# A change to a kernel

A Trainium2 kernel in raw Bass. Each change is traced through the code before it is run; then its result is given, and at the end why.

## The inputs

The reference program's inputs, by name, type and shape:

~~~text
L0_attn_x: float32 [2, 1024, 128]
L0_attn_Wq: float32 [128, 128]
L0_attn_bq: float32 [128]
L0_attn_Wk: float32 [128, 128]
L0_attn_bk: float32 [128]
L0_attn_Wv: float32 [128, 128]
L0_attn_bv: float32 [128]
L0_ffn_router_w: float32 [8, 128]
L0_ffn_w1: float32 [8, 128, 512]
L0_ffn_b1: float32 [8, 512]
L0_ffn_w2: float32 [8, 512, 128]
L0_ffn_b2: float32 [8, 128]
L0_c: float32 [2, 128]
L0_wmod: float32 [128, 768]
L1_attn_Wq: float32 [128, 1024]
L1_attn_Wk: float32 [128, 1024]
L1_attn_Wv: float32 [128, 1024]
L1_attn_Wo: float32 [1024, 128]
L1_attn_rel_emb: float32 [32, 16]
L1_ffn_wi: float32 [512, 128]
L1_ffn_bi: float32 [512]
L1_ffn_wo: float32 [128, 512]
L1_ffn_bo: float32 [128]
L1_ffn_lora_A: float32 [8, 16, 128]
L1_ffn_lora_B: float32 [8, 512, 16]
L1_ffn_gate_w: float32 [8, 128]
L1_ffn_gate_b: float32 [8]
L1_c: float32 [2, 128]
L1_wmod: float32 [128, 768]
~~~

## The kernel

This version passes the check below. Parts that the changes do not touch are left out, as marked.

~~~python
from contextlib import ExitStack
import numpy as np
import concourse.bass as bass
from concourse import mybir
F32 = mybir.dt.float32
F32R = mybir.dt.float32r
BF16 = mybir.dt.bfloat16
U32 = mybir.dt.uint32
I32 = mybir.dt.int32
ALU = mybir.AluOpType
ACT = mybir.ActivationFunctionType
AX = mybir.AxisListType
P = 128
B, S, D = 2, 1024, 128
TB = S // P
NT = B * TB
E = 8
F = 512
FC = F // P
N = B * S
CAP = -(-3 * N // (2 * E))
CT = CAP // P
# ... lines 23 to 27 left out
QK_SCALE = float(D) ** -0.5
# ... lines 29 to 49 left out
def build(nc, rel_hot, L0_attn_x, L0_attn_Wq, L0_attn_bq, L0_attn_Wk, L0_attn_bk, L0_attn_Wv, L0_attn_bv,
# ... lines 51 to 54 left out
    with ExitStack() as ctx:
# ... lines 56 to 60 left out
        slots_in = nc.dram_tensor("slots_in", (E * CAP + N, D), F32, kind="Internal").ap()
        slots_out = nc.dram_tensor("slots_out", (E * CAP, D), F32, kind="Internal").ap()
        bias_vec = nc.dram_tensor("bias_vec", (H, VEC), F32, kind="Internal")
        x = sb("x", [P, NT, D])
        with nc.sbuf_tensor("rows_mod", [P, NT, D], F32) as rows_mod:
            pass
        masked = sb("masked", [P, 2, 2, 512], F32R)
        with nc.sbuf_tensor("arena", [P, 8 * N], F32) as arena:
# ... lines 69 to 73 left out
        hT = sb("hT", [P, N])
        ident = sb("ident", [P, P])
        mod = sb("mod", [P, 2, B, 4, D])
        modc = sb("modc", [P, 2, 4, B])
        bst = sb("bst", [P, NT, 6])
        mv = sb("mv", [P, NT, 2])
        cols = sb("cols", [P, ROWS])
        probs = sb("probs", [P, 2, S])
        raw_qk = sb("raw_qk", [P, 2, CK])
        wo_out = sb("wo_out", [P, 2, 2, 2, D])
        with nc.sbuf_tensor("first", [P, 4, S], F32) as first:
            pass
        qk0 = sb("qk0", [P, 4, S], F32R)
        with nc.sbuf_tensor("probsT", [P, 2, 2, TB, P], F32) as probsT:
            pass
        qk1 = sb("qk1", [P, 4, S], F32R)
        qk = (qk0, qk1)
        V1 = sb("V1", [P, 2, TB, P])
        wpair = sb("wpair", [P, 2, 3, P])
        lowrank = sb("lowrank", [P, 2, 512], F32R)
        strips = sb("strips", [P, 2, 2, STRIP])
        Rsb = sb("Rsb", [P, 1, P])
        nmax = sb("nmax", [P, 2 * RING])
        rsum = sb("rsum", [P, 2, 8])
        rinv = sb("rinv", [P, 2, 8])
        woall = sb("woall", [P, PAIRS, D])
        wog = sb("wog", [P, B, PAIRS, D])
        st = sb("st", [P, 8, NT])
        iota8 = st[:, 1, 0:E]
        def part(region, at, n):
# ... lines 104 to 110 stand in the diff
        before = part(arena, 15876, 64).bitcast(BF16)
        ones = part(arena, 15940, 64).bitcast(BF16)
        hot1b = part(arena, 16004, 68).bitcast(BF16).rearrange("p (t e) -> p t e", e=E)
        slot_s = part(arena, 16072, NT).bitcast(U32)
        slot_g = part(arena, 16088, NT).bitcast(U32)
        iota_n = part(arena, 16104, NT)
        iota_c = part(arena, 16120, E)
        base_b = part(arena, 16128, E // 2).bitcast(BF16)
        flat = strips[:, :, :, :].rearrange("p a h n -> p (a h n)")
        q0T, k0T = part(flat, 0, N), part(flat, N, N)
        v0 = part(flat, 2 * N, N).rearrange("p (t d) -> p t d", t=NT)
        w0raw = part(flat, 3 * N, 384).rearrange("p (w d) -> p w d", w=3)
        w0T = part(flat, 3 * N + 384, 384).rearrange("p (w d) -> p w d", w=3)
        bvb = part(flat, 3 * N + 768, D)
        w0v = part(flat, 3 * N + 896, B * D).rearrange("p (b d) -> p b d", b=B)
        bvg = part(flat, 3 * N + 1152, B * D).rearrange("p (b d) -> p b d", b=B)
        raw = part(flat, 0, 13 * P).rearrange("p (w d) -> p w d", w=13)
        wT = part(flat, 13 * P, 13 * P).rearrange("p (w d) -> p w d", w=13)
        bob = part(flat, 26 * P, D)
        wo_gated = woall[:, :, :].rearrange("p (b c) d -> p b c d", b=B)
# ... lines 131 to 136 stand in the diff
        tmp = probsT[:, :, :, :, :].rearrange("p a h k q -> p (a h k) q")
        tmp1 = tmp[:, 0:NT, :]
# ... lines 139 to 145 stand in the diff
        routers = (rt, V1[:, 0, 1:7, :].rearrange("p a (t e) -> p a t e", e=E))
        rows = V1[0:ROWS, 1, 0, :]
        vec_sb = arena[0:H, 8192:8192 + VEC]
        hot_sb = arena[32:32 + BUCKETS, 8192:8192 + VEC]
        rel_sb = arena[32:32 + BUCKETS, 8192 + VEC:8192 + VEC + H]
        zero_rows = part(arena, 11264, E * CAP)
        SC = [ps("SC0", 2 * 512), ps("SC1", 2 * 512)]
        PTW = ps("PT", 2 * 512)
        PT = [PTW[:, 0:512], PTW[:, 512:1024]]
        CX = ps("CX", 512)
        MI = ps("MI", 512)
        CX0 = [CX[:, 0:P], MI[:, 0:P]]
        four = [PT[0], PT[1], CX[:, :], MI[:, :]]
        vec_banks = [PT[0], SC[0][:, 0:512], PT[1], SC[1][:, 0:512]]
        four_sc = [SC[0][:, 0:512], SC[0][:, 512:1024], SC[1][:, 0:512], SC[1][:, 512:1024]]
        sems = {}
        def ev(name):
            if name not in sems:
                sems[name] = ctx.enter_context(nc.semaphore("s_" + name))
            return sems[name]
# ... lines 166 to 168 left out
        def y_bank(k, t):
            return (MI if k == 3 and t >= 2 else CX)[:, t * P:(t + 1) * P]
# ... lines 171 to 185 left out
        fill_banks = [PT[0], PT[1], four_sc[3], CX[:, :], MI[:, :], four_sc[1],
                      PT[1], four_sc[1], four_sc[3], four_sc[2], PT[1], four_sc[1]]
        order0 = list(range(TB)) + list(range(NT - 1, TB - 1, -1))
# ... lines 189 to 196 left out
        def load_weights(sp, p):
            for n, w in enumerate((L1_attn_Wq, L1_attn_Wk, L1_attn_Wv)):
# ... lines 199 to 209 left out
        chunk_at = {(u - 1) * TB + i: (u, c) for u in range(1, UNITS) for c, i in enumerate(slots_of(u))}
# ... lines 211 to 221 left out
        def rows_bank(n, k):
            if n == 3 and k >= 2:
                return (MI[:, :], PT[1])[k - 2]
            if n == 2 and k >= 2:
                return MI[:, :]
            if n == 0:
                return four_sc[(0, 1, 1, 3)[k]]
            if n == 1:
                return four_sc[(3, 1, 0, 2)[k]]
            return four_sc[k]
        def chunk_bank(u, c):
            return four[c % 4] if u == 0 else MI[:, :]
        def act_chunk(act, u, c):
            kind, q = chunk_of(u, c)
            act.wait_ge(ev("proj_full"), 2 * (6 * u + c + 1))
            if kind == "v":
                if u >= 2:
                    act.wait_ge(ev("pv_done"), 4 * (u - 1))
                act.copy(V1[:, u % 2, 4 * q:4 * q + 4, :].rearrange("p t d -> p (t d)"), chunk_bank(u, c)).then_inc(ev("high_out"), 1)
# ... lines 241 to 248 left out
        def dve_chunk(dve, u, c):
# ... lines 250 to 254 left out
            dve.scalar_tensor_tensor(out=qk[u % 2][:, k + 1, q * CK:(q + 1) * CK], in0=chunk_bank(u, c),
                                     scalar=-1.0 if kind == "q" else 1.0,
                                     in1=qk[u % 2][:, k, q * CK:(q + 1) * CK].bitcast(F32),
                                     op0=ALU.mult, op1=ALU.subtract).then_inc(ev("low_out"), 1)
        def pool_chunk(pool, u, c):
# ... lines 260 to 269 left out
            pool.tensor_tensor(qk[u % 2][:, k + 1, at], raw_qk[:, c % 2, :], qk[u % 2][:, k, at].bitcast(F32),
                               ALU.subtract).then_inc(ev("low_out"), 1)
        def pe_chunk(pe, u, c):
# ... lines 273 to 279 left out
            bank = chunk_bank(u, c)
# ... lines 281 to 288 left out
            rhs = hT[:, b * S + q * CK:b * S + (q + 1) * CK]
            if kind == "q":
                rhs = bass.AP(hT, b * S + S - 1 - q * CK, [[N, P], [-1, CK]])
            for t in range(4 if kind == "v" else 1):
                for r in range(2):
                    mine = slice(r * DK, (r + 1) * DK)
                    if kind == "v":
                        at = b * S + (4 * q + t) * P + r * DK
                        ins = pe.matmul(bank[mine, t * P:(t + 1) * P], hT[:, at:at + DK], wpair[:, p % 2, 2, :], start=True, stop=True)
                    else:
                        ins = pe.matmul(bank[mine, :], wpair[:, p % 2, "qk".index(kind), mine], rhs, start=True, stop=True)
                    if t == 3 or kind != "v":
                        ins.then_inc(ev("proj_full"), 1)
        def pe_scores(pe, n):
# ... lines 303 to 311 left out
            for k in range(2):
                for m, (qp, kp) in enumerate(((0, 2), (0, 3), (1, 2))):
# ... lines 314 to 319 left out
        def pe_turn(pe, n, hd):
# ... lines 321 to 330 left out
            for t in range(TB):
                for r in range(2):
                    mine = slice(r * DK, r * DK + DK)
                    ins = pe.transpose(PT[r][:, t * DK:(t + 1) * DK], soft[mine, n % RING, hd, t * P:(t + 1) * P],
# ... lines 335 to 337 left out
        def pe_values(pe, g, half):
# ... lines 339 to 346 left out
            for t in range(4 * half, 4 * half + 4):
                for hd in range(2):
                    ins = pe.matmul(CX[hd * DK:(hd + 1) * DK, 0:2 * P], V1[:, vb, t, hd * DK:(hd + 1) * DK],
# ... lines 350 to 352 left out
        def pe_wo(pe, g):
# ... lines 354 to 361 left out
            for t in range(2):
                for hd in range(2):
                    mine = slice(hd * DK, hd * DK + DK)
                    dst = CX[:, (2 + t) * P:(3 + t) * P] if hd == 0 else MI[:, t * P:(t + 1) * P]
# ... lines 366 to 369 left out
        def pe_weights(pe, j):
# ... lines 371 to 377 left out
            for w in range(4 * j, min(4 * j + 4, 13)):
                ins = pe.transpose(MI[:, (w % 4) * P:(w % 4 + 1) * P], raw[:, w, :], ident[:, :])
# ... lines 380 to 401 left out
        def act_turned(act, n):
# ... lines 403 to 405 left out
            act.copy(turned_out(n, 0), turned_in(0)).then_inc(ev("ptA_out"), 1)
        def act_turned_half(act, n):
# ... lines 408 to 410 left out
            act.copy(turned_out(n, 1)[:, 1, :, :], PT[1][:, :].rearrange("p (t q) -> p t q", t=TB)).then_inc(ev("ptB_half"), 1)
# ... lines 412 to 418 left out
        def act_ctx(act, g):
# ... lines 420 to 423 left out
            act.copy(ctxs[:, g % 4, :], CX[:, 0:2 * P]).then_inc(ev("ctx_out"), 1)
        def act_slot(act, n):
# ... lines 426 to 432 left out
            elif what == "turn":
                act.wait_ge(ev("ffn_turned"), a + 1)
                w = min(4, 13 - 4 * a)
                act.copy(wT[:, 4 * a:4 * a + w, :].rearrange("p w d -> p (w d)"), MI[:, 0:w * P]).then_inc(ev("wT_ready"), 1)
# ... lines 437 to 452 left out
        def dve_turned(dve, n):
# ... lines 454 to 456 left out
            dve.tensor_copy(turned_out(n, 1)[:, 0, :, :], PT[0][:, :].rearrange("p (t q) -> p t q", t=TB)).then_inc(ev("ptB_out"), 1)
        def dve_wo(dve, g):
# ... lines 459 to 461 left out
            for hd, bank in ((1, MI[:, 0:2 * P]), (0, CX[:, 2 * P:4 * P])):
                dve.wait_ge(ev("woA_full" if hd == 0 else "woB_full"), g + 1)
                dve.tensor_tensor(wo_out[:, g % 2, hd, :, :], bank.rearrange("p (t d) -> p t d", d=D),
                                  bc_rows(rinv[:, hd, 2 * g % 8:2 * g % 8 + 2], D),
                                  ALU.mult).then_inc(ev("woA_out" if hd == 0 else "woB_out"), 1)
        def dve_slot(dve, n):
# ... lines 468 to 478 left out
            if n == TILES - 2:
                dve.wait_ge(ev("inverse_ready"), 3)
                for t in range(TB):
                    ins = dve.tensor_scalar(h[:, t, :], x[:, t, :], mv[:, t, 0:1], st[:, 5, t:t + 1], ALU.subtract, ALU.mult)
# ... lines 483 to 502 left out
        def _(sp):
            sp.dma_start(x[:, tiles(0), :], L0_attn_x[0].rearrange("(t p) d -> p t d", p=P)).then_inc(ev("ld_x0"), 16)
            sp.dma_start(rows[C_B1:C_B1 + 32, :], L0_ffn_b1.rearrange("e (c f) -> (e c) f", c=FC)).then_inc(ev("ld_rows"), 16)
            sp.dma_start(rows[C_BQ:C_BQ + 1, :], L0_attn_bq.unsqueeze(0)).then_inc(ev("ld_rows"), 16)
            sp.dma_start(rows[C_BK:C_BK + 1, :], L0_attn_bk.unsqueeze(0)).then_inc(ev("ld_rows"), 16)
            sp.dma_start(rows[C_BI:C_BI + FC, :], L1_ffn_bi.rearrange("(c f) -> c f", c=FC)).then_inc(ev("ld_rows"), 16)
# ... lines 509 to 512 left out
            for n, w in enumerate((L0_attn_Wq, L0_attn_Wk, L0_attn_Wv)):
# ... lines 514 to 516 left out
            sp.dma_start(bvb, L0_attn_bv.unsqueeze(0).to_broadcast([P, D])).then_inc(ev("ld_bv"), 16)
# ... lines 518 to 521 left out
            sp.dma_start(w1, L0_ffn_w1.rearrange("e d f -> d e f")).then_inc(ev("ld_w1"), 16)
            sp.dma_start(w2, L0_ffn_w2.rearrange("e (c f) d -> f e c d", c=FC)).then_inc(ev("ld_w2"), 16)
            sp.dma_start(b2b, L0_ffn_b2.unsqueeze(0).to_broadcast([P, E, D])).then_inc(ev("ld_b2"), 16)
            sp.wait_ge(ev("zeros"), 1)
            sp.dma_start(slots_in[0:E * CAP, :].rearrange("(p r) d -> p (r d)", p=P), zero_rows).then_inc(ev("slots_zeroed"), 16)
            load_weights(sp, 0)
            sp.wait_ge(ev("vec_ready"), 4)
            sp.dma_start(bias_vec.ap(), vec_sb).then_inc(ev("vec_stored"), 16)
            sp.wait_ge(ev("vec_stored"), 16)
            sp.wait_ge(ev("scattered"), 16 * NT)
            for e in range(E):
                sp.dma_start(slot_rows[:, e * CT:(e + 1) * CT, :],
                             slots_in[e * CAP:(e + 1) * CAP, :].rearrange("(t p) d -> p t d", p=P)).then_inc(ev("slots_loaded%d" % e), 16)
            sp.wait_ge(ev("pv0"), NT)
            sp.wait_ge(ev("scores0"), NT)
            load_strips(sp, 0)
            load_strips(sp, 1)
            for e in range(E):
                sp.wait_ge(ev("expert_out"), e + 1)
                sp.dma_start(slots_out[e * CAP:(e + 1) * CAP, :].rearrange("(t p) d -> p t d", p=P),
# ... lines 542 to 549 left out
            sp.dma_start(raw[:, WI:WI + FC, :], L1_ffn_wi.rearrange("(c p) d -> p c d", p=P)).then_inc(ev("ld_ffn"), 16)
            sp.dma_start(raw[:, LA, :], L1_ffn_lora_A.rearrange("e r d -> (e r) d")).then_inc(ev("ld_ffn"), 16)
            sp.dma_start(raw[:, WO:WO + FC, :], L1_ffn_wo.rearrange("d (c f) -> d c f", c=FC)).then_inc(ev("ld_ffn"), 16)
            for c in range(FC):
                sp.dma_start(raw[:, LB + c, :].rearrange("f (e r) -> f e r", e=E),
                             L1_ffn_lora_B[:, c * P:(c + 1) * P, :].rearrange("e f r -> f e r")).then_inc(ev("ld_ffn"), 16)
            sp.dma_start(bob, L1_ffn_bo.unsqueeze(0).to_broadcast([P, D])).then_inc(ev("ld_ffn"), 16)
# ... lines 557 to 565 left out
        def _(pool):
# ... lines 567 to 574 left out
            link(pool.memset(mask0, 0.0))
            pool.affine_select(out=mask0[:, S - P:S], in_=mask0[:, S - P:S], compare_op=ALU.is_ge, fill=FAR, base=0,
# ... lines 577 to 584 left out
            pool.iota(iota_n, [[P, NT]], base=E * CAP, channel_multiplier=1,
                      allow_small_or_imprecise_dtypes=True).then_inc(ev("consts"), 1)
            pool.iota(iota_c, [[CAP, E]], base=0, channel_multiplier=0,
                      allow_small_or_imprecise_dtypes=True).then_inc(ev("consts"), 1)
            pool.memset(zero_rows, 0.0).then_inc(ev("zeros"), 1)
            def gate(layer, m, scratch):
                g = mod[:, layer, :, m, :]
                up, down, pos = [scratch[:, 2 * k:2 * k + 2, :] for k in range(3)]
                pool.tensor_scalar(pos, g, 0.0, None, ALU.is_ge)
                pool.tensor_scalar(up, g, 0.25, None, ALU.max)
                link(pool.tensor_scalar(down, g, -0.25, None, ALU.min))
                link(pool.tensor_tensor(up, up, down, ALU.subtract))
                link(pool.tensor_tensor(up, up, pos, ALU.mult))
                link(pool.tensor_tensor(g, up, down, ALU.add))
# ... lines 599 to 606 left out
                    ins = pool.tensor_tensor(y, y, t, ALU.mult)
                    if k < 2:
                        link(ins)
                ins.then_inc(ev("inverse_ready"), 1)
            def scatter(b):
                pool.wait_ge(ev("slot_numbers"), b + 1)
                for t in range(b * TB, b * TB + TB):
                    pool.indirect_dma_start(slots_in, bass.IndirectOffsetOnAxis(ap=slot_s[:, t:t + 1], axis=0),
                                            rows_mod[:, t, :], None).then_inc(ev("scattered"), 16)
            pool.wait_ge(ev("mod_copied"), 2)
            gate(0, 0, rows_mod)
            pool.wait_ge(ev("w0T_ready"), 1)
            pool.wait_ge(ev("ld_bv"), 16)
            pool.tensor_tensor(w0v, bc_tiles(w0T[:, 2, :], B), mod[:, 0, :, 0, :], ALU.mult)
            pool.tensor_tensor(bvg, bc_tiles(bvb, B), mod[:, 0, :, 0, :], ALU.mult).then_inc(ev("gate0_folded"), 1)
            gate(0, 3, rows_mod)
            link(pool.tensor_scalar(mod[:, 0, :, 2, :], mod[:, 0, :, 2, :], 1.0, None, ALU.add))
            pool.sem_inc(ev("mod0_ready"), 1)
            pool.wait_ge(ev("var_ready"), batches_until(1, 0))
            inverse_roots(tiles(0))
# ... lines 627 to 642 stand in the diff
                for t in range(b * TB, b * TB + TB):
                    pool.indirect_dma_start(tmp1[:, t, :], None, slots_out,
                                            bass.IndirectOffsetOnAxis(ap=slot_g[:, t:t + 1], axis=0)).then_inc(ev(gathered_sem(t)), 16)
            gather(0)
            pool.wait_ge(ev("h_ready"), 10)
            gather(1)
            for q in (2, 3):
                rows_in = tmp1[:, quarter(q), :]
                pool.wait_ge(ev("gathered%d" % q), 16 * 4)
                link(pool.tensor_tensor(rows_in, rows_in, bc_rows(st[:, 7, quarter(q)], D), ALU.mult))
                link(pool.tensor_tensor(rows_in, rows_in, bc_tiles(mod[:, 0, 1, 3, :], 4), ALU.mult))
                pool.tensor_tensor(x[:, quarter(q), :], x[:, quarter(q), :], rows_in, ALU.add).then_inc(ev("x_gathered"), 1)
            pool.wait_ge(ev("var_ready"), batches_until(2, 1))
            inverse_roots(tiles(1))
            def split_weights(w):
                pool.wait_ge(ev("wT_ready"), (1, 4)[w])
                full = wT[:, (WI, LB)[w]:(WI, LB)[w] + FC, :].rearrange("p c d -> p (c d)")
                link(pool.tensor_copy(w_parts[:, w, 0, :], full))
                pool.tensor_tensor(w_parts[:, w, 1, :], full, w_parts[:, w, 0, :].bitcast(F32),
                                   ALU.subtract).then_inc(ev("ffn_w_split"), 1)
            def split_rows(k):
                pool.wait_ge(ev("hT_ready"), 12 + k + 1)
                at = slice(k * 512, (k + 1) * 512)
                link(pool.tensor_copy(h_ffn[0][:, at], hT[:, at]))
                pool.tensor_tensor(h_ffn[1][:, at], hT[:, at], h_ffn[0][:, at].bitcast(F32),
                                   ALU.subtract).then_inc(ev("ffn_h_split"), 1)
            def gate_weights():
                pool.wait_ge(ev("wT_ready"), 3)
                for b in range(B):
# ... lines 672 to 674 left out
                    pool.tensor_tensor(wo_gated[:, b, :, :], wT[:, WO:WO + FC, :], bc_tiles(g, FC), ALU.mult).then_inc(ev("wo_gated"), 1)
# ... lines 676 to 692 left out
        def _(act):
            act.wait_ge(ev("rows_turned"), 1)
            act.copy(cols[:, 0:NROWS], MI[:, 0:NROWS]).then_inc(ev("cols_ready"), 1)
# ... lines 696 to 698 left out
            act.copy(w0T.rearrange("p w d -> p (w d)"), SC[0][:, 0:384]).then_inc(ev("w0T_ready"), 1)
            def norm_out(n, batches=(0, 1), halves=(0, 1)):
# ... lines 701 to 705 left out
                for k in [2 * b + half for b in batches for half in halves]:
                    act.wait_ge(ev("h_turned"), 4 * n + k + 1)
                    dst = hT[:, k * 512:(k + 1) * 512]
                    if n == 2:
                        dst = bass.AP(hT, reversed_block(k) * 512 + 511, [[N, P], [-1, 512]])
# ... lines 711 to 713 left out
            def mod_out(layer):
                for b in range(B):
                    act.wait_ge(ev("mod_full"), 2 * layer + b + 1)
                    act.copy(mod[:, layer, b, :, :].rearrange("p m d -> p (m d)"),
                             four_sc[(2, 3, 1, 3)[2 * layer + b]]).then_inc(ev("mod_copied"), 1)
            def fills_out(b):
                for f, (kind, fb, half) in enumerate(fills0):
# ... lines 721 to 734 left out
            def turned0(j):
                act.wait_ge(ev("pt0_full"), j + 1)
                if j >= 4:
                    act.wait_ge(ev("pv0"), j - 3)
                at = (j % 4) * TB
                act.copy(tmp[:, at:at + width0(j) // P, :].rearrange("p k q -> p (k q)"),
# ... lines 741 to 750 left out
            exp0(3)
            turned0(1)
            turned0(2)
            norm_out(0, (1,))
            fills_out(1)
            for i in range(4, NT + 2):
                if i < NT:
                    exp0(i)
                if i >= 5:
                    turned0(i - 2)
                if i == 14:
                    norm_out(1, (0,))
            def vec_out(k):
                act.wait_ge(ev("vec_full"), k + 1)
                act.mul(vec_sb[:, k * 512:(k + 1) * 512], vec_banks[k][0:H, :], -1.0).then_inc(ev("vec_ready"), 1)
            def exp_logits0(b):
                act.wait_ge(ev("logits_shifted"), b + 1)
                act.activation(rt[:, 3, tiles(b), :], rt[:, 0, tiles(b), :], ACT.Exp).then_inc(ev("router_exp"), 1)
            vec_out(0)
            vec_out(1)
# ... lines 771 to 776 stand in the diff
            for e in range(E):
                for c in range(FC):
# ... lines 779 to 785 stand in the diff
                act.activation(st[:, 3, quarter(k)], st[:, 2, quarter(k)], ACT.Sqrt).then_inc(ev("root_quarter"), 1)
                if k == 0:
                    norm_out(2, (0,), (0,))
            act.activation(rsum[:, 1, 7:8], ident[:, 0:1], ACT.Exp)
            for c in range(2):
                act_chunk(act, 0, c)
            norm_out(2, (0,), (1,))
            for c in range(2, 6):
                act_chunk(act, 0, c)
            act_exp(act, 0, 0)
            act_exp(act, 0, 1)
            for n in range(3):
                act_turned(act, n)
                act_exp(act, n + 1, 0)
                act_turned_half(act, n)
                act_exp(act, n + 1, 1)
            act_turned(act, 3)
            act_exp(act, 4, 0)
            norm_out(2, (1,), (0,))
            act_turned_half(act, 3)
# ... lines 806 to 822 left out
            def low_out(k):
                act.wait_ge(ev("low_full"), k + 1)
                if k >= 1:
                    act.wait_ge(ev("masked"), 2 * k)
                act.copy(lowrank[:, 0, :], MI[:, :]).then_inc(ev("low_ready"), 1)
            def relu_out(k, j):
                for c in range(FC):
                    n = k * 8 + j * FC + c
# ... lines 831 to 833 left out
                    act.activation(act_r[:, j, c, :], four_sc[n % 4], ACT.Relu,
# ... lines 835 to 850 left out
        def _(dve):
# ... lines 852 to 856 left out
            tt, ts, red = dve.tensor_tensor, dve.tensor_scalar, dve.tensor_reduce
# ... lines 858 to 872 left out
            def inverse_roots(some):
# ... lines 874 to 876 left out
                for _ in range(3):
                    link(tt(t, y, y, ALU.mult))
                    link(tt(t, t, half, ALU.mult))
                    link(dve.scalar_tensor_tensor(out=y, in0=t, scalar=1.5, in1=y, op0=ALU.add, op1=ALU.mult))
            def rows_out(some, h=h):
                for t in range(some.start, some.stop):
                    ins = ts(h[:, t, :], x[:, t, :], mv[:, t, 0:1], st[:, 5, t:t + 1], ALU.subtract, ALU.mult)
                    if t % 4 == 3:
                        ins.then_inc(ev("h_ready"), 1)
            def silu():
# ... lines 887 to 889 left out
                tt(siluT, siluT, cols[:, C_C:C_C + 4], ALU.mult).then_inc(ev("silu_ready"), 1)
                ts(cols[:, C_BQS:C_BQS + 1], cols[:, C_BQ:C_BQ + 1], -QK_SCALE, None, ALU.mult).then_inc(ev("bq_scaled"), 1)
            def mod_columns(layer):
                dve.wait_ge(ev("modc_full"), layer + 1)
                view = MI[:, 64:72].rearrange("p (m b) -> p m b", m=4)
                dve.tensor_copy(modc[:, layer, 0:4:2, :], view[:, 0:4:2, :]).then_inc(ev("modc_ready"), 1)
                ts(modc[:, layer, 1:4:2, :], view[:, 1:4:2, :], 1.0, None, ALU.add).then_inc(ev("modc_ready"), 1)
            def values0(f):
# ... lines 898 to 901 left out
                tt(v0[:, t0:t0 + 4, :], fill_banks[f].rearrange("p (t d) -> p t d", d=D), bc_tiles(bvg[:, b, :], 4),
                   ALU.add).then_inc(ev("v0_out"), 1)
            def biased0(i):
# ... lines 905 to 908 left out
                dve.tensor_tensor_reduce(exps0[i % 4][:, 0:w], scores_bank0(i)[:, 0:w], mask0[:, S - w:S], 1.0, 3.4e38,
                                         ALU.add, ALU.min, nmax[:, i % 4:i % 4 + 1]).then_inc(ev("nmax0"), 1)
            def added0(j):
# ... lines 912 to 914 left out
                dve.wait_ge(ev("pv0"), j + 1)
# ... lines 916 to 935 left out
            def router_choice(b):
                some = tiles(b)
                lg = router_logits((PT[1], MI)[b], TB)
                dve.wait_ge(ev("logits_full"), b + 1)
                link(red(st[:, 7, some], lg, AX.X, ALU.max))
                link(tt(rt[:, 0, some, :], lg, bc_rows(st[:, 7, some], E), ALU.subtract))
                dve.sem_inc(ev("logits_shifted"), 1)
# ... lines 943 to 945 left out
                link(tt(rt[:, 2, some, :], bc_tiles(iota8, TB), bc_rows(st[:, 6, some], E), ALU.is_equal))
                dve.tensor_copy(hot1b[:, b * TB + 1:b * TB + TB + 1, :], rt[:, 2, some, :]).then_inc(ev("hot_ready"), 1)
                link(tt(rt[:, 1, some, :], rt[:, 2, some, :], bc_tiles(iota_c, TB), ALU.mult))
                link(red(st[:, 5, some], rt[:, 1, some, :], AX.X, ALU.add))
                link(ts(st[:, 5, some], st[:, 5, some], float(CAP - 1), None, ALU.add))
            def slot_places(b):
                some = tiles(b)
                ranks = ((PT[1][:, 64:128], CX[:, 0:64])[b]).rearrange("p (t e) -> p t e", e=E)
                dve.wait_ge(ev("ranks_full"), b + 1)
                link(tt(rt[:, 1, some, :], rt[:, 2, some, :], ranks, ALU.mult))
                link(red(st[:, 4, some], rt[:, 1, some, :], AX.X, ALU.add))
                tt(st[:, 3, some], st[:, 4, some], st[:, 5, some], ALU.is_le)
                link(tt(st[:, 6, some], st[:, 4, some], iota_n[:, some], ALU.subtract))
                link(tt(st[:, 6, some], st[:, 6, some], st[:, 3, some], ALU.mult))
                tt(slot_s[:, some], st[:, 6, some], iota_n[:, some], ALU.add).then_inc(ev("slot_numbers"), 1)
                tt(slot_g[:, some], st[:, 4, some], st[:, 5, some], ALU.min).then_inc(ev("gather_numbers"), 1)
            def slot_weights(b):
# ... lines 963 to 966 left out
                link(tt(st[:, 7, some], st[:, 6, some], st[:, 3, some], ALU.mult))
            def router_logits(bank, n):
                return bank[:, 0:n * E].rearrange("p (t e) -> p t e", e=E)
# ... lines 970 to 981 left out
            for i in range(4, NT):
# ... lines 983 to 991 left out
                    rows_out(tiles(0), rows0)
            stats0(NT - 4)
            router_choice(0)
            added0(NT - 3)
            stats0(NT - 3)
            added0(NT - 2)
            stats0(NT - 2)
            slot_places(0)
            added0(NT - 1)
            stats0(NT - 1)
            dve.wait_ge(ev("var_ready"), batches_until(1, 1))
            inverse_roots(tiles(1))
            rows_out(tiles(1), rows0)
            dve.wait_ge(ev("h_ready"), 8)
            dve.wait_ge(ev("mod0_ready"), 1)
            link(tt(rows_mod[:, tiles(1), :], rows0[:, tiles(1), :], bc_tiles(mod[:, 0, 1, 2, :], TB), ALU.mult))
            tt(rows_mod[:, tiles(1), :], rows_mod[:, tiles(1), :], bc_tiles(mod[:, 0, 1, 1, :], TB), ALU.add).then_inc(ev("rows_mod_ready"), 1)
            router_choice(1)
            slot_places(1)
# ... lines 1011 to 1017 stand in the diff
                link(dve.reciprocal(st[:, 4, some], root))
                link(tt(st[:, 4, some], st[:, 4, some], var, ALU.mult))
                link(tt(st[:, 4, some], st[:, 4, some], root, ALU.add))
                link(ts(st[:, 4, some], st[:, 4, some], 0.5, None, ALU.mult))
                link(dve.reciprocal(st[:, 5, some], st[:, 4, some]))
                for t in range(some.start, some.stop):
                    ins = ts(h[:, t, :], x[:, t, :], mv[:, t, 0:1], st[:, 5, t:t + 1], ALU.subtract, ALU.mult)
                    if t % 4 == 3:
                        ins.then_inc(ev("h_ready"), 1)
            def router_shift(step, some, lg):
                r = routers[1]
                dve.wait_ge(ev("logits_full"), step + 1)
                dve.wait_ge(ev("ld_ffn"), 16 * 9)
                link(tt(r[:, 0, some, :], lg, bc_tiles(gbb, some.stop - some.start), ALU.add))
                link(red(st[:, 7, some], r[:, 0, some, :], AX.X, ALU.max))
                tt(r[:, 0, some, :], r[:, 0, some, :], bc_rows(st[:, 7, some], E), ALU.subtract).then_inc(ev("logits_shifted"), 1)
            def router_probs(step, some):
                r = routers[1]
                dve.wait_ge(ev("router_exp"), step + 1)
                link(red(st[:, 6, some], r[:, 1, some, :], AX.X, ALU.add))
                link(dve.reciprocal(st[:, 6, some], st[:, 6, some]))
                link(tt(r[:, 0, some, :], r[:, 1, some, :], bc_rows(st[:, 6, some], E), ALU.mult))
            def first_max(r, some, best, hot):
                n = some.stop - some.start
                link(red(st[:, best, some], r[:, 0, some, :], AX.X, ALU.max))
                link(tt(r[:, 1, some, :], r[:, 0, some, :], bc_rows(st[:, best, some], E), ALU.is_equal))
                link(tt(r[:, 1, some, :], r[:, 1, some, :], bc_tiles(iota8, n), ALU.mult))
                link(red(st[:, 6, some], r[:, 1, some, :], AX.X, ALU.min))
                link(tt(r[:, hot, some, :], bc_tiles(iota8, n), bc_rows(st[:, 6, some], E), ALU.is_equal))
            def router_choices(some):
                r = routers[1]
                first_max(r, some, 7, 2)
                link(dve.scalar_tensor_tensor(out=r[:, 0, some, :], in0=r[:, 2, some, :], scalar=-2.0, in1=r[:, 0, some, :],
                                              op0=ALU.mult, op1=ALU.add))
                first_max(r, some, 5, 3)
# ... lines 1053 to 1060 stand in the diff
                if e + 2 < E:
                    slots_out_of_bank(e + 2)
                dve.wait_ge(ev("expert_full"), e + 1)
                tt(slot_rows[:, e * CT:(e + 1) * CT, :], PT[e % 2][:, 0:CAP].rearrange("p (t d) -> p t d", d=D),
                   bc_tiles(b2b[:, e, :], CT), ALU.add).then_inc(ev("expert_out"), 1)
            def scaled_tile(t):
                dve.wait_ge(ev("gathered_tile%d" % t), 16)
                return dve.scalar_tensor_tensor(out=tmp1[:, t, :], in0=tmp1[:, t, :], scalar=st[:, 7, t:t + 1],
                                                in1=mod[:, 0, t // TB, 3, :], op0=ALU.mult, op1=ALU.mult)
            def added_tiles(a, b):
                link(tt(x[:, a:b, :], x[:, a:b, :], tmp1[:, a:b, :], ALU.add))
                for t in range(a, b):
                    ins = dve.bn_stats(bst[:, t, :], x[:, t, :])
                link(ins)
                for t in range(a, b):
                    ins = dve.bn_aggr(mv[:, t, :], bst[:, t, :])
                link(ins)
            def quarter_variance(q):
                ts(st[:, 2, quarter(q)], mv[:, quarter(q), 1], EPS, None, ALU.add).then_inc(ev("var_quarter"), 1)
                dve.wait_ge(ev("var_quarter"), q + 1)
# ... lines 1081 to 1120 left out
            def low_masked(k):
                dve.wait_ge(ev("low_ready"), k + 1)
                tt(lowrank[:, 1, :], MI[:, :], lowrank[:, 0, :].bitcast(F32), ALU.subtract).then_inc(ev("low_split"), 1)
                dve.wait_ge(ev("low_split"), k + 1)
                for j in range(2):
# ... lines 1126 to 1128 left out
                    tt(masked[:, j, 0, :], PT[j][:, :], lowrank[:, 0, :].bitcast(F32), ALU.mult)
                    tt(masked[:, j, 1, :], PT[j][:, :], lowrank[:, 1, :].bitcast(F32), ALU.mult).then_inc(ev("masked"), 1)
            def hidden_sums(k):
                for c in range(FC):
                    dve.wait_ge(ev("relu_out"), 8 * k + FC + c + 1)
                    tt(act_r[:, 0, c, :], act_r[:, 0, c, :], act_r[:, 1, c, :], ALU.add).then_inc(ev("hidden_sum"), 1)
# ... lines 1135 to 1176 left out
            router_shift(3, tiles(1), router_logits(MI, TB))
# ... lines 1178 to 1192 left out
        def _(pe):
            mm = pe.matmul
            def keep_clock(bank, n):
                for _ in range(n):
                    mm(bank[:, 0:P], ident[:, :], ident[:, :], start=True, stop=True)
            pe.wait_ge(ev("consts"), 1)
            keep_clock(PT[0], 6)
            pe.wait_ge(ev("ld_rows"), 16 * 8)
            pe.transpose(MI[:, 0:NROWS], rows[0:NROWS, :], ident[0:NROWS, 0:NROWS]).then_inc(ev("rows_turned"), 1)
            keep_clock(PT[0], 3)
# ... lines 1203 to 1206 left out
            def mod_columns(layer):
                for n, m in enumerate((0, 1, 3, 4)):
                    ins = mm(MI[:, 64 + 2 * n:66 + 2 * n], wmod[layer][:, m * D:(m + 1) * D], siluT[:, 2 * layer:2 * layer + 2],
                             start=True, stop=True)
                ins.then_inc(ev("modc_full"), 1)
            def mod_vectors(layer):
                for b in range(B):
                    mm(four_sc[(2, 3, 1, 3)[2 * layer + b]], siluT[:, 2 * layer + b:2 * layer + b + 1].to_broadcast([P, P]),
                       wmod[layer][:, 2 * D:6 * D], start=True, stop=True).then_inc(ev("mod_full"), 1)
# ... lines 1216 to 1218 left out
            def turn_rows(n, k):
# ... lines 1220 to 1223 left out
                ins.then_inc(ev("h_turned"), 1)
            keep_clock(PT[0], 4)
# ... lines 1226 to 1229 left out
            def fill(f):
# ... lines 1231 to 1243 left out
                if kind == "v":
                    pe.wait_ge(ev("gate0_folded"), 1)
                    for t in range(4):
                        ins = mm(fill_banks[f][:, t * P:(t + 1) * P], hT[:, at + t * P:at + (t + 1) * P], w0v[:, b, :],
                                 start=True, stop=True)
                else:
                    ins = mm(fill_banks[f], w0T[:, "qk".index(kind), :], hT[:, at:at + 512], start=True, stop=True)
                ins.then_inc(ev("proj0_full"), 1)
            def scores0(i):
# ... lines 1253 to 1265 left out
                for k in range(0, w, 512):
                    m = min(512, w - k)
                    ins = mm(scores_bank0(i)[:, k:k + m], q0T[:, t * P:(t + 1) * P], k0T[:, b * S + k:b * S + k + m],
# ... lines 1269 to 1277 left out
            def context0(j):
# ... lines 1279 to 1285 left out
                for t in range(n):
                    ins = mm(CX0[j % 2], tmp[:, (j % 4) * TB + t, :], v0[:, order0[j] // TB * TB + t, :],
                             start=(t == 0), stop=(t == n - 1))
                ins.then_inc(ev("pv0"), 1)
            def logits0(b):
                bank = (PT[1], MI)[b]
# ... lines 1292 to 1294 left out
                for t in range(TB):
                    at = (b * TB + t) * P
                    ins = mm(bank[:, t * E:(t + 1) * E], hT[:, at:at + P], cols[:, C_RW:C_RW + E], start=True, stop=True)
                ins.then_inc(ev("logits_full"), 1)
            def ranks0(b):
                bank = (PT[1][:, 64:128], CX[:, 0:64])[b]
# ... lines 1301 to 1304 left out
                else:
                    pe.wait_ge(ev("att0_out"), NT)
                mm(bank, ones, base_b.unsqueeze(1).to_broadcast([P, TB, E]), start=True, stop=False, skip_group_check=True)
                for t in range(b * TB + TB):
# ... lines 1309 to 1311 left out
                    mm(bank[:, at * E:], ones, hot1b[:, t:t + 1, :].to_broadcast([P, TB - at, E]),
                       start=False, stop=False, skip_group_check=True)
                ins = mm(bank, before, hot1b[:, b * TB + 1:b * TB + TB + 1, :].rearrange("p t e -> p (t e)"), start=False, stop=True,
# ... lines 1315 to 1333 left out
            for i in range(4, NT + 3):
                if i < NT:
                    scores0(i)
                if 5 <= i < NT + 2:
# ... lines 1338 to 1347 left out
            def bias_columns(k):
                mm(vec_banks[k][0:H, :], rel_sb, hot_sb[:, k * 512:(k + 1) * 512], start=True, stop=True).then_inc(ev("vec_full"), 1)
# ... lines 1350 to 1352 left out
            keep_clock(four_sc[3], 16)
            pe.wait_ge(ev("vec_ready"), 2)
            turn_rows(1, 2)
            keep_clock(four_sc[3], 5)
            turn_rows(1, 3)
            keep_clock(four_sc[3], 6)
            logits0(1)
            ranks0(1)
            pe.wait_ge(ev("slot_numbers"), 1)
            bias_columns(2)
            bias_columns(3)
            pe.wait_ge(ev("ld_wmod1"), 16)
            pe.wait_ge(ev("hot_ready"), 2)
            pe.wait_ge(ev("logits_shifted"), 2)
            mod_columns(1)
            mod_vectors(1)
            pe.wait_ge(ev("vec_ready"), 1)
            keep_clock(PT[0], 30)
            pe.wait_ge(ev("scattered"), 16 * NT)
            pe.wait_ge(ev("slot_numbers"), 2)
            pe.wait_ge(ev("modc_ready"), 4)
            def turn_slots(e):
                pe.wait_ge(ev("slots_loaded%d" % e), 16)
                if e >= 2:
                    pe.wait_ge(ev("slotT_ready"), e - 1)
                for t in range(CT):
                    ins = pe.transpose((CX, MI)[e % 2][:, t * P:(t + 1) * P], slot_rows[:, e * CT + t, :], ident[:, :])
# ... lines 1380 to 1386 stand in the diff
            for e in range(E + 1):
                if e < E:
                    pe.wait_ge(ev("slotT_ready"), e + 1)
# ... lines 1390 to 1397 stand in the diff
                    d = e - 1
                    pe.wait_ge(ev("gelu_out"), d * FC + FC)
                    if d >= 2:
# ... lines 1401 to 1407 stand in the diff
            turn_rows(2, 0)
            pe.wait_ge(ev("hT_ready"), 9)
            for c in range(2):
                pe_chunk(pe, 0, c)
            turn_rows(2, 1)
            pe_chunk(pe, 0, 2)
            pe.wait_ge(ev("hT_ready"), 10)
            pe_chunk(pe, 0, 3)
            pe_chunk(pe, 0, 4)
            pe_scores(pe, 0)
            pe_chunk(pe, 0, 5)
            pe.wait_ge(ev("wog_ready"), 2)
            for n in range(3):
                pe_slot(pe, n)
            pe_scores(pe, 4)
            pe_turn(pe, 3, 0)
            pe_values(pe, 0, 1)
            turn_rows(2, 2)
            pe_turn(pe, 3, 1)
# ... lines 1427 to 1440 left out
            def router_logits(b, bank):
                pe.wait_ge(ev("hT_ready"), 12 + 2 * b + 2)
                for t in range(TB):
                    at = (b * TB + t) * P
                    ins = mm(bank[:, t * E:(t + 1) * E], hT[:, at:at + P], cols[:, C_GW:C_GW + E], start=True, stop=True)
                ins.then_inc(ev("logits_full"), 1)
            def base(k):
                pe.wait_ge(ev("ffn_h_split"), k + 1)
                for c in range(FC):
# ... lines 1450 to 1453 left out
                    for n, (wp, hp) in enumerate(passes):
                        mm(four_sc[c], w_parts[:, 0, wp, c * P:(c + 1) * P], h_ffn[hp][:, k * 512:(k + 1) * 512],
                           start=(n == 0), stop=False, skip_group_check=True)
            def low(k):
# ... lines 1458 to 1461 left out
                mm(MI[:, :], wT[:, LA, :], hT[:, k * 512:(k + 1) * 512], start=True, stop=True).then_inc(ev("low_full"), 1)
            def masks(k):
                for j in range(2):
                    pe.wait_ge(ev("hot_wide"), 2 * k + j + 1)
                    if k >= 1:
                        pe.wait_ge(ev("masked"), 2 * (k - 1) + j + 1)
                    for t in range(4):
                        ins = pe.transpose(PT[j][:, t * P:(t + 1) * P], hot_wide[:, j, t, :], ident[:, :])
                    ins.then_inc(ev("mask_full"), 1)
            def lora(k, j):
                for c in range(FC):
                    n = k * 8 + j * FC + c
                    if j == 1:
                        pe.wait_ge(ev("relu_out"), n - 3)
                    pe.wait_ge(ev("masked"), 2 * k + j + 1)
                    for m, (wp, hp) in enumerate(passes):
                        ins = mm(four_sc[c], w_parts[:, 1, wp, c * P:(c + 1) * P], masked[:, j, hp, :],
                                 start=False, stop=(m == 2), skip_group_check=True)
                    ins.then_inc(ev("inter_full"), 1)
            def y_rows(k):
# ... lines 1482 to 1486 left out
                for c in range(FC):
                    pe.wait_ge(ev("hidden_sum"), FC * k + c + 1)
                    for t in range(4):
                        ins = mm(y_bank(k, t), act_r[:, 0, c, t * P:(t + 1) * P], wo_gated[:, k // 2, c, :],
                                 start=(c == 0 and (t == 0 or (k == 3 and t == 2))), stop=(c == FC - 1),
# ... lines 1492 to 1515 left out
            pe.wait_ge(ev("masked"), 4)
            turn_rows(3, 3)
            lora(1, 1)
            router_logits(1, MI)
# ... lines 1520 to 1537 left out
def kernel(**inputs):
# ... lines 1539 to 1547 left out
    args.append(nc.dram_tensor("out_0", (B, S, D), F32, kind="ExternalOutput").ap())
# ... lines 1549 to 1551 left out
~~~

## The check

Each version is built for the chip and then run in the instruction-level simulator with its race detector on. The run must end, and the outputs must be finite and agree with the reference within bounds. A version can fail by a data race, a semaphore race, a deadlock, NaN or inf, wrong values, a read of memory that it has not written, or a refusal by the build. The simulator fills memory that was never written with NaN and refuses most reads of bytes that still belong to an earlier tile.

## Change 1, to the kernel above

~~~diff
--- before.py
+++ after.py
@@ -104,7 +104,6 @@
             return region[:, at:at + n]
         w1 = part(arena, 0, E * F).rearrange("p (e f) -> p e f", e=E)
         w2 = part(arena, 4096, E * F).rearrange("p (e c d) -> p e c d", e=E, c=FC)
-        slotT = part(arena, 8192, E * CAP)
         slot_rows = part(arena, 11264, E * CAP).rearrange("p (t d) -> p t d", t=E * CT)
         wmod = [part(arena, 14336, 768), part(arena, 15104, 768)]
         siluT = part(arena, 15872, 4)
@@ -131,6 +130,7 @@
         bo_gated = part(flat, 28 * P, B * D).rearrange("p (b d) -> p b d", b=B)
         gbb = part(flat, 27 * P, E)
         h_ffn = [qk0[:, 0:2, :].rearrange("p a n -> p (a n)"), qk0[:, 2:4, :].rearrange("p a n -> p (a n)")]
+        w1_split = [w[:, :, :].rearrange("p a (h f) -> p (a h) f", f=F) for w in (qk1, qk0)]
         passes = ((0, 0), (1, 0), (0, 1))
         hot_wide = part(flat, 0, 8 * P).rearrange("p (j t d) -> p j t d", j=2, t=4)
         h = probs[:, :, :].rearrange("p a (t d) -> p (a t) d", d=D)
@@ -139,7 +139,8 @@
         rows0 = first[:, 0:2, :].rearrange("p a (t d) -> p (a t) d", d=D)
         exps0 = (probs[:, 0, :], probs[:, 1, :], first[:, 2, :], first[:, 3, :])
         mask0 = raw_qk[:, :, :].rearrange("p a n -> p (a n)")
-        gelu = tmp[:, 0:24, :].rearrange("p (a c t) q -> p a c (t q)", a=2, c=FC)
+        gelu = [w[:, 0:FC * CAP].rearrange("p (c n) -> p c n", c=FC) for w in (hT, probs[:, :, :].rearrange("p a n -> p (a n)"))]
+        gate_scratch = mask0.rearrange("p (t d) -> p t d", d=D)
         act_r = tmp.rearrange("p (a c t) q -> p a c (t q)", a=2, c=FC)
         b2b = V1[:, 0, :, :]
         rt = V1[:, 1, 1:7, :].rearrange("p a (t e) -> p a t e", e=E)
@@ -627,16 +628,17 @@
             pool.wait_ge(ev("h_ready"), 6)
             link(pool.tensor_tensor(rows_mod[:, tiles(0), :], rows0[:, tiles(0), :], bc_tiles(mod[:, 0, 0, 2, :], TB), ALU.mult))
             link(pool.tensor_tensor(rows_mod[:, tiles(0), :], rows_mod[:, tiles(0), :], bc_tiles(mod[:, 0, 0, 1, :], TB), ALU.add))
+            pool.sem_inc(ev("rows_read"), 1)
             pool.wait_ge(ev("slots_zeroed"), 16)
             scatter(0)
             pool.wait_ge(ev("rows_mod_ready"), 1)
             scatter(1)
             pool.wait_ge(ev("mod_copied"), 4)
-            gate(1, 0, tmp[:, 24:30, :])
+            gate(1, 0, gate_scratch)
             pool.wait_ge(ev("ld_wo"), 16)
             for b in range(B):
                 pool.tensor_tensor(wog[:, b, :, :], woall[:, :, :], bc_tiles(mod[:, 1, b, 0, :], PAIRS), ALU.mult).then_inc(ev("wog_ready"), 1)
-            gate(1, 3, tmp[:, 24:30, :])
+            gate(1, 3, gate_scratch)
             pool.sem_inc(ev("mod1_ready"), 1)
             pool.wait_ge(ev("slots_stored"), 16 * E)
             def gather(b):
@@ -771,6 +773,10 @@
             norm_out(1, (1,))
             exp_logits0(0)
             exp_logits0(1)
+            act.wait_ge(ev("ld_w1"), 16)
+            act.wait_ge(ev("pv0"), NT)
+            for e in range(E):
+                act.copy(w1_split[0][:, e, :], w1[:, e, :]).then_inc(ev("w1_high"), 1)
             vec_out(2)
             vec_out(3)
             mod_out(1)
@@ -779,7 +785,7 @@
                     act.wait_ge(ev("hidden_full"), e * FC + c + 1)
                     if e >= 2:
                         act.wait_ge(ev("expert_full"), e - 1)
-                    act.activation(gelu[:, e % 2, c, 0:CAP], four_sc[c][:, 0:CAP], ACT.Gelu,
+                    act.activation(gelu[e % 2][:, c, 0:CAP], four_sc[c][:, 0:CAP], ACT.Gelu,
                                    bias=cols[:, e * FC + c:e * FC + c + 1]).then_inc(ev("gelu_out"), 1)
             for k in range(2):
                 act.wait_ge(ev("var_quarter"), k + 1)
@@ -1011,7 +1017,11 @@
             for b in range(B):
                 slot_weights(b)
             mod_columns(1)
-            dve.wait_ge(ev("vec_stored"), 16)
+            dve.wait_ge(ev("rows_read"), 1)
+            dve.wait_ge(ev("h_turned"), 8)
+            for e in range(E):
+                dve.wait_ge(ev("w1_high"), e + 1)
+                tt(w1_split[1][:, e, :], w1[:, e, :], w1_split[0][:, e, :].bitcast(F32), ALU.subtract).then_inc(ev("w1_low"), 1)
             dve.wait_ge(ev("ld_b2"), 16)
             def norm_scaled(some):
                 root, var = st[:, 3, some], st[:, 2, some]
@@ -1053,8 +1063,13 @@
                 tt(r[:, 3, some, :], r[:, 3, some, :], r[:, 2, some, :], ALU.subtract)
                 link(tt(st[:, 7, some], st[:, 7, some], st[:, 5, some], ALU.add))
             def slots_out_of_bank(e):
+                bank = (CX, MI)[e % 2][:, 0:CAP]
                 dve.wait_ge(ev("slots_turned"), e + 1)
-                dve.tensor_copy(slotT[:, e * CAP:(e + 1) * CAP], (CX, MI)[e % 2][:, 0:CAP]).then_inc(ev("slotT_ready"), 1)
+                if e >= 2:
+                    dve.wait_ge(ev("hidden_full"), FC * (e - 1))
+                dve.tensor_copy(masked[:, e % 2, 0, 0:CAP], bank).then_inc(ev("slot_high"), 1)
+                dve.wait_ge(ev("slot_high"), e + 1)
+                tt(masked[:, e % 2, 1, 0:CAP], bank, masked[:, e % 2, 0, 0:CAP].bitcast(F32), ALU.subtract).then_inc(ev("slotT_ready"), 1)
             for e in range(2):
                 slots_out_of_bank(e)
             for e in range(E):
@@ -1380,7 +1395,7 @@
                 ins.then_inc(ev("slots_turned"), 1)
             turn_slots(0)
             turn_slots(1)
-            pe.wait_ge(ev("ld_w1"), 16)
+            pe.wait_ge(ev("w1_low"), E)
             pe.wait_ge(ev("ld_w2"), 16)
             pe.wait_ge(ev("mod_copied"), 4)
             pe.wait_ge(ev("vec_ready"), 4)
@@ -1390,8 +1405,10 @@
                     for c in range(FC):
                         if e >= 1:
                             pe.wait_ge(ev("gelu_out"), (e - 1) * FC + c + 1)
-                        mm(four_sc[c][:, 0:CAP], w1[:, e, c * P:(c + 1) * P], slotT[:, e * CAP:(e + 1) * CAP],
-                           start=True, stop=True).then_inc(ev("hidden_full"), 1)
+                        for m, (wp, hp) in enumerate(passes):
+                            ins = mm(four_sc[c][:, 0:CAP], w1_split[wp][:, e, c * P:(c + 1) * P], masked[:, e % 2, hp, 0:CAP],
+                                     start=(m == 0), stop=(m == 2))
+                        ins.then_inc(ev("hidden_full"), 1)
                     if e + 2 < E:
                         turn_slots(e + 2)
                 if e >= 1:
@@ -1401,7 +1418,7 @@
                         pe.wait_ge(ev("expert_out"), d - 1)
                     for t in range(CT):
                         for c in range(FC):
-                            ins = mm(PT[d % 2][:, t * P:(t + 1) * P], gelu[:, d % 2, c, t * P:(t + 1) * P], w2[:, d, c, :],
+                            ins = mm(PT[d % 2][:, t * P:(t + 1) * P], gelu[d % 2][:, c, t * P:(t + 1) * P], w2[:, d, c, :],
                                      start=(c == 0), stop=(c == FC - 1))
                     ins.then_inc(ev("expert_full"), 1)
             pe.wait_ge(ev("gelu_out"), E * FC)
~~~

### Trace

1. Hunks in order.
 - `slotT` (arena 8192..11264) goes.
 - `w1_split` views qk1 and qk0 as [P, 8, 512] F32R.
 - `gelu` moves from `tmp[:, 0:24, :]` to the first 1536 columns of hT and probs; `gate_scratch` is a view of mask0 (raw_qk).
 - Pool gains `rows_read` and uses the new scratch in `gate(1, 0)` and `gate(1, 3)`.
 - ACT gains eight copies that increment `w1_high`; the Gelu output index changes.
 - DVE loses the `vec_stored` wait, gains waits on `rows_read` and `h_turned`, and eight subtractions that increment `w1_low`.
 - `slots_out_of_bank` writes masked as high and low parts, with `slot_high` between them.
 - PE waits for `w1_low` instead of `ld_w1`, runs three passes per hidden chunk, and indexes gelu anew.

2. Shapes. CAP = 6144/16 = 384, CT = 3, FC*CAP = 1536. hT has 2048 columns and probs 2*1024 = 2048, so both hold gelu. qk0 and qk1 have 4096 elements = 8*512. mask0 is viewed in tiles of 128; `gate` takes tiles 0..5, and `mask0[:, S - P:S]` shows 1024 elements, so 8 tiles. masked's last dim is 512, at least 384. Every view is in range.

3. Aliases. probsT (4096 elements) is allocated and released just before qk1 of the same size, and `first` likewise before qk0. rows_mod (2048) likewise precedes masked (2048). So w1_split[0] lies on tmp, w1_split[1] on rows0 and exps0[2..3], and masked on rows_mod. Each needs its old readers finished.

4. Does ACT overwrite tmp while layer 0 still reads it? Its printed reader is `context0`, whose last matmul increments `pv0`. ACT waits `pv0` >= NT = 16 after its own last `turned0`. Other printed tmp users, before the later gathers and `act_r`, were gelu at tiles 0:24 and gate's scratch at tiles 24:30, inside qk1; gelu now uses hT and probs, and both gate calls now use mask0. Closed by `act.wait_ge(ev("pv0"), NT)`.

5. Does DVE overwrite `first` too early? rows0 tiles(0) are read by Pool's linked multiply; `pool.sem_inc(ev("rows_read"), 1)` follows two linked operations. Tiles(1) are read by DVE itself. `turn_rows(1, k)` on PE increments `h_turned` four times per n, so 8 means n = 0 and n = 1 are done; n = 2 comes only after the experts. exps0 readers precede `pv0` = 16, which ACT awaited before `w1_high`. All three readers are covered.

6. Is mask0 free for gate? Its last printed reader is `biased0(15)` on DVE, signalled by `nmax0`, which precedes the exponentials, transposes and `pv0` = 16. ACT passes that before `mod_out(1)`, and Pool waits `mod_copied` 4. The reuse of raw_qk for chunks comes after ACT's `var_quarter` waits, which depend on gathers issued after the linked gate steps. Closed both ways.

7. w1 split loop. e = 0: ACT writes row 0, w1_high = 1; DVE waits 1 and subtracts. e = 4: waits 5. e = 7: waits 8, w1_low = 8. PE waits E = 8 before any hidden matmul. `w1_high` and `w1_low` each have one incrementing engine. The subtraction reads the rounded F32R value through a bitcast, so high plus low rebuilds w1.

8. masked against scatter. The scatters read rows_mod by DMA. DVE's first write waits `slots_turned` 1; PE had waited `scattered` 16*NT before `turn_slots(0)`. 256 is the full count for all sixteen DMAs, and the Trainium skill says only the full increment shows that data landed. Ordered.

9. Slot loop. e = 0, 1: no reuse wait. e = 2: waits hidden_full 4*(2-1) = 4, so expert 0's twelve matmuls, counted on each third pass, are done with masked half 0. e = 5: waits 16, experts 0..3. e = 7: waits 24, experts 0..5. The banks: `turn_slots(e)` for e = 2 waits slotT_ready 1, now incremented by the subtraction, the second reader of the bank; the copy is finished because DVE waits slot_high e+1 first. The subtraction has one PSUM input, within the PSUM page's limit.

10. Could that new wait close a cycle? PE trip 0 needs slotT_ready 1, hidden(0) gives 4, then turns slot 2. Trip 1 needs slotT_ready 2, which came before DVE's main loop; it runs hidden(1), turns slot 3, gives expert_full 1. DVE trip 0 handles slot 2 on slots_turned 3 and hidden_full 4, both available, then expert_full 1. Trip 5 needs slot 7: hidden_full 24 from PE trip 5, slots_turned 8 at the end of that trip. PE trip 6 needs slotT_ready 7, from DVE trip 4. No cycle.

11. Startup cycle? ACT stops for `ld_w1`; SP issues that DMA before its waits on `zeros` and `vec_ready`. Lines 518 to 521 are left out and not judged. DVE's `h_turned` 8 follows from PE `turn_rows(1, 3)`, earlier in PE's order than `mod_columns(1)`, which DVE has just consumed. `router_exp` comes from ACT before the copies. Nothing waits backwards.

12. gelu in hT. First Gelu waits hidden_full 1; PE's earlier hT readers (`fill`, `logits0`) precede it, and the PSUM page has matmuls complete in program order. Afterwards `norm_out(2, (0,), (0,))` rewrites hT after h_turned 9, which follows PE's last expert matmul.

13. gelu in probs. Old readers of exps0[0..1] ended before `pv0` 16. The later h writes into probs come on DVE after its own wait for expert_full 8. Ordered.

14. Later reuse. The gathers write tmp1, which is qk1, after `slots_stored` 16*E, reached only after all expert_out and so after every hidden matmul. qk0 is rewritten by chunk evacuation after `proj_full`, later in PE order. masked returns in `low_masked`, much later.

15. The dropped `vec_stored` wait protected the vec_sb bytes at 8192 from slotT. The new slot copies go to masked, and SP still waits `vec_stored` before loading slots, so anything after the experts follows it.

16. Matmul operands: both F32R, stationary 128 columns, moving 384, one bank each, start on m = 0 and stop on m = 2. The dropped low-by-low product is tiny, and the same `passes` serve `base` and `lora`. Reuse of four_sc[c] is held by gelu_out (e-1)*4+c+1.

17. Weighing. No printed line gives a fault. The riskiest access is w1_split[0] over tmp, closed by the `pv0` wait and the moves of gelu and gate's scratch; next is masked reuse, closed by `FC * (e - 1)`. Unseen users of slotT or tmp remain a small risk. The forecast is a pass.

Verdict before the run: it passes the check (chance of passing: 88 in 100).

### Result

The version passed the check. It also gave the right result on a Trainium2 chip.

## Why change 1 passed

A near version failed with a data race:

~~~text
RaceCondition: Single-core race (core 0)
WRITE(qk0) without proper synchronization with prior op READ(first) which is Pool instruction #47, but this WRITE is only synchronized with Pool instructions through #46.
Prior Instruction I-249 :  PL TensorTensor wait:S[s_h_ready]>=6 out=[dt.float32@rows_mod_set:[[2048, 128], [1, 1024]]] in=[dt.float32@first_set:[[4096, 128], [1, 1024]], dt.float32@mod_set+256:[[2048, 128], [0, 8], [1, 128]]] op=AluOpType.mult  update:S[s_pool_step]++1
[cut]
~~~

From that version to this one (the hunks that bear on the fault; 6 others are left out):

~~~diff
--- before.py
+++ after.py
@@ -629,4 +629,5 @@
             link(pool.tensor_tensor(rows_mod[:, tiles(0), :], rows0[:, tiles(0), :], bc_tiles(mod[:, 0, 0, 2, :], TB), ALU.mult))
             link(pool.tensor_tensor(rows_mod[:, tiles(0), :], rows_mod[:, tiles(0), :], bc_tiles(mod[:, 0, 0, 1, :], TB), ALU.add))
+            pool.sem_inc(ev("rows_read"), 1)
             pool.wait_ge(ev("slots_zeroed"), 16)
             scatter(0)
@@ -1016,4 +1018,6 @@
                 slot_weights(b)
             mod_columns(1)
+            dve.wait_ge(ev("rows_read"), 1)
+            dve.wait_ge(ev("h_turned"), 8)
             for e in range(E):
                 dve.wait_ge(ev("w1_high"), e + 1)
~~~

The riskiest access is DVE's write of `w1_split[1]`. It lies on qk0, which takes the bytes of the released `first`, and `rows0` is a view of those bytes.

Pool reads `rows0[:, tiles(0), :]` in the linked multiply. The message names that read: Pool instruction #47, I-249, after `s_h_ready` >= 6, with the write synchronized with Pool only through #46. The writer is likely the `w1_low` subtraction; the message gives only "WRITE(qk0)".

The near version's DVE loop waits only for `w1_high`, which ACT increments, so nothing tells DVE that Pool #47 has finished. Here `pool.sem_inc(ev("rows_read"), 1)` follows that multiply and the linked add, and `dve.wait_ge(ev("rows_read"), 1)` stands before the first subtraction.

The increment is a separate instruction, and the PSUM page warns that a trailing one is no completion signal. It relies on `link`, whose body is left out. I-249's update of `s_pool_step` and the clean run support that it waits.

`dve.wait_ge(ev("h_turned"), 8)` similarly covers PE's `turn_rows` for n = 0 and 1, whose reads of rows0 are inferred because the body is left out; its removal alone was not run.

The rule comes from the message and the code: a write over reused bytes must be ordered after every engine's last reads of them, here by a wait directly on that engine or on one that had itself waited for it.

The trace in hindsight. The forecast was right. Step 5 decided it: it identified Pool's rows0 multiply as a reader of qk0's bytes and closed it with `rows_read`, exactly the pair in the near version's message.

Step 10 has one false detail: "`slots_turned` 8 at the end of that trip". In PE trip 5 `turn_slots(7)` comes before the `if e >= 1:` part, so before expert 4's matmuls. The absence of a cycle stands.

The recounts hold: `hidden_full` 4, 16 and 24, `scattered` 256, `h_turned` 8 and 9.

Step 5 rested on `link`, and step 11 left lines 518 to 521 open. The pass settles, for the simulator, both of these and the doubt about unseen users of slotT or tmp. The separate chip run also gave the right result.

To carry over. When new data is placed on a buffer that reuses released bytes, list each engine that last read those bytes under any older view, and find the wait on that engine's completion before the first write.
